# A change to a kernel

A Trainium2 kernel in raw Bass. Each change is traced through the code before it is run; then its result is given, and at the end why.

## The inputs

From the reference program:

~~~python
kernel_name = 'mk_gnn_preln_d1_gnn_r32_9c816e'
~~~

The reference program's inputs, by name, type and shape:

~~~text
x: float32 [3125, 128]
src: int32 [103125]
dst: int32 [103125]
edge_attr_16: float32 [103125, 16]
L0_gnn_W1: float32 [5, 256, 256]
L0_gnn_B1: float32 [5, 256]
L0_gnn_BNW: float32 [5, 256]
L0_gnn_BNB: float32 [5, 256]
L0_gnn_W2: float32 [5, 128, 256]
L0_gnn_B2: float32 [5, 128]
L0_gnn_EW: float32 [5, 128, 16]
L0_gnn_EB: float32 [5, 128]
~~~

## The kernel

This version passes the check below. Parts that the changes do not touch are left out, as marked.

~~~python
import concourse.bass as bass
from concourse import mybir
from contextlib import ExitStack
P = 128
N_NODES, D = 3125, 128
N_EDGES, EDGE_F = 103125, 16
HID = 2 * D
LAYERS = 5
EPS = 1e-5
NODE_TILES = -(-N_NODES // P)
LAST_ROWS = N_NODES - (NODE_TILES - 1) * P
REC = 1 + EDGE_F
EXACT = 256
GW = 6
SG = 3
SC = SG * GW
COLS = 25 * 7 * SC
STRIPS = COLS // SC
GROUPS = COLS // GW
CHUNKS = 7
CW = COLS // CHUNKS
CSTRIPS = CW // SC
T = 2
WIN = T * P
STEP = 8
AW = NODE_TILES * GW
SLOTS = 2
CNT_BANKS = 3
FIRSTS = -(-N_EDGES // WIN) - 1
LIN = (FIRSTS + 1) * WIN
PAIRS = LIN + WIN
FAR = 1 << 20
GB = 106
BLOCKS = -(-GROUPS // GB)
ROW_TILES = 33
RUN = 11
TILES = ROW_TILES * NODE_TILES
STEPS = -(-(-(-N_EDGES // P)) // RUN)
DW = 40
LEAD = 2
ATTR_PARTS = ((0, 2), (2, 6), (6, 12), (12, 18), (18, 25))
SELF_TILE = TILES
BATCH = 5
PAD_TILES = TILES + NODE_TILES
BATCHES = PAD_TILES // BATCH
UNITS = -(-NODE_TILES // 4)
UW = 4 * P
TERMS = 6
SK = TERMS * REC
PIECES = 2
LN_SCALE = 1024.0
TOP = 2.0 ** 14
ALU = mybir.AluOpType
ACT = mybir.ActivationFunctionType
F32, BF16, FP16, I32 = mybir.dt.float32, mybir.dt.bfloat16, mybir.dt.float16, mybir.dt.int32
AX = mybir.AxisListType
W1A, W2T, B1, BNW, BNB, B2 = 0, 256, 512, 514, 516, 518
WP_COLS = 646
W1B, EWB = 0, 256
MP_COLS = 256 + SK
PLUS1, S_A, S_B, M_A, M_B, EPSC, ZERO, STACK = 0, 1, 2, 3, 4, 5, 6, 8
C_COLS = STACK + SK
ds = bass.ds
STAGE, DST_AT, TAB_AT, X_AT, ATTR_AT = 616, 1640, 1706, 1772, 2028
COUNT_AT, KEYS_AT, KEYS_OUT_AT = 0, 8, 9
MOMENTS_AT, SD_AT, SHIFT_AT, NORM_AT = 18, 24, 26, 27
AGG0_AT, AGG0_SPAN = 74, 100
class Steps:
    def __init__(self, engine, sem, base=0):
        self.engine, self.sem, self.base, self.n = engine, sem, base, 0
    def then(self, ins):
        self.n += 1
        ins.then_inc(self.sem, 1)
        self.engine.wait_ge(self.sem, self.base + self.n)
def window_of(i, q):
    return P * (i // 3) + 43 * (i % 3) + 4 * q - 17
def last_step(c):
    return max(i for i in range(STEPS) if window_of(i, 0) < (c + 1) * CW)
def step_strip(i):
    return max(i - LEAD, 0)
# ... lines 81 to 89 left out
def agg0_steps(u):
    n = CHUNKS * NODE_TILES - NODE_TILES
    return [(j // NODE_TILES, j % NODE_TILES) for j in range(n) if AGG0_AT + j * AGG0_SPAN // n == u]
def gin_program(nc, x, first, dst_lin, pair_lin, src, dst, attr, consts, wpack, mpack, out, rest_dram):
    assert COLS % CHUNKS == 0 and CW % SC == 0 and CHUNKS % 2 == 1 and UNITS % 2 == 1
    assert SG * AW <= 512 and PAD_TILES % BATCH == 0 and TILES * P >= N_EDGES and STEPS * RUN <= TILES
    with ExitStack() as whole:
        def sem(name):
            return whole.enter_context(nc.semaphore(name))
        def sb(ctx, name, shape, dt):
            return ctx.enter_context(nc.sbuf_tensor(name, shape, dt))
        banks = [whole.enter_context(nc.psum_tensor(f"bank{i}", [P, 512], F32)) for i in range(8)]
        adj_t = sb(whole, "adj", [P, NODE_TILES * COLS], BF16)
        adj = adj_t[:, :].rearrange("p (k c) -> p k c", k=NODE_TILES)
        hp_t = sb(whole, "h_pieces", [P, NODE_TILES * PIECES * D], FP16)
        hp = hp_t[:, :].rearrange("p (k s f) -> p k s f", k=NODE_TILES, s=PIECES)
        h1 = sb(whole, "h1", [P, 2, COLS], F32)
        agg0 = h1[:, 1, :]
        s6 = sb(whole, "edge_sums", [SK, COLS], BF16)
        cst = sb(whole, "const_rows", [P, C_COLS], F32)
        wp = sb(whole, "weights", [P, WP_COLS], F32)
        mp = h1[:, 0, COLS - MP_COLS:COLS]
        ident = sb(whole, "ident", [P, P], BF16)
        flag = sb(whole, "flag", [1, 1], I32)
        def units(view, u):
            return view[:, 4 * u:min(4 * u + 4, NODE_TILES)]
        def rest_view(c):
            return h1[:, 0, :].bitcast(BF16)[:, ds(c * (2 * CW), CW)]
        l_c = sem("consts_loaded")
        l_wp = sem("weights_loaded")
        l_mp = sem("edge_weights_loaded")
        hp_done = sem("h_pieces_done")
        with ExitStack() as ctx:
            key_a = sb(ctx, "key_a", [P, BLOCKS * GB, T, 2], BF16)
            tot = sb(ctx, "counted", [P, STRIPS], F32)
            iota_a = sb(ctx, "iota_a", [P, AW], BF16)
            iota_lo = sb(ctx, "iota_lo", [P, P], BF16)
# ... lines 127 to 138 left out
            def carver():
                cut = [0]
                def carve(n, dt=BF16):
                    a = cut[0]
                    cut[0] += n if dt == BF16 else 2 * n
                    assert cut[0] <= 2 * (COLS - MP_COLS)
                    v = h1_words[:, a:cut[0]]
                    return v if dt == BF16 else v.bitcast(dt)
                return carve
# ... lines 148 to 161 left out
            def row_st(b):
                return words[0:GB, 3 * b, s0:s0 + WIN]
            def hi_st(b):
                return words[0:GB, 3 * b, s0 + WIN:s0 + 2 * WIN]
            def pair_st(b):
                return words[0:GB, 3 * b + 1, s0:s0 + 2 * WIN]
            def rel_st(b):
                return wordsf[0:GB, 3 * b + 2, s0:s0 + WIN]
            def lo_st(b):
                return adj[0:GB, 3 * b + 2, STAGE + 2 * WIN:STAGE + 3 * WIN]
            def a_st(b):
                return adj[0:GB, 3 * b + 2, STAGE + 3 * WIN:STAGE + 4 * WIN]
            first_i = words[:, 3 * BLOCKS, s0:s0 + FIRSTS]
            def less_st(b):
                return wordsf[0:GB, 3 * BLOCKS + 1 + b, s0:s0 + FIRSTS]
# ... lines 177 to 215 left out
            s_mv = sem("ln_moments")
            s_sd = sem("ln_deviation")
            s_sh = sem("ln_shift_made")
            s_y = sem("ln_normalised")
            s_hi = sem("ln_high_piece")
            s_own = sem("own_edges_added")
            s_agg0 = sem("first_layer_chunk")
            s_agg0_ev = sem("first_layer_chunk_out")
            s_tot = sem("counted_reduced")
            s_all = sem("counted_summed")
            cnt_ps, att_ps, stack_ps, agg0_ps = banks[0:CNT_BANKS], banks[3:5], banks[5], banks[6:8]
            PIECES_OWN = diag_pieces()
            def out_view(u):
                return adj[:, :, ds(u * SC, SC)].rearrange("p k (g m) -> p g k m", g=SG)
            def bank_view(b):
                return cnt_ps[b][:, 0:SG * AW].rearrange("p (g k m) -> p g k m", g=SG, m=GW)
            def equal(out, values, key, n, j):
                pairs = values[:, 0:n].rearrange("p (c t) -> p c t", t=2)
                return nc.vector.tensor_tensor(out.rearrange("p (j c t) -> p j c t", j=j, t=2),
                                               pairs.unsqueeze(1).to_broadcast([P, j, n // 2, 2]),
                                               key.unsqueeze(2).to_broadcast([P, j, n // 2, 2]), ALU.is_equal)
            def agg0_products(k, c, bank, stop):
                for s in range(PIECES):
                    last = nc.tensor.matmul(bank[:, 0:CW], hp[:, k, s, :], adj[:, k, ds(c * CW, CW)],
                                            start=(k == 0 and s == 0), stop=stop and s == PIECES - 1)
                return last
            def stack(w):
                return nc.tensor.matmul(stack_ps[0:SK, 0:w], cst[0:REC, STACK:STACK + SK], sums[:, 0:w],
                                        start=True, stop=True, skip_group_check=True)
            def take_off(diag, w):
                return nc.tensor.matmul(stack_ps[0:SK, 0:w], diag[:, :], piece[:, 0:w], start=False, stop=True,
                                        skip_group_check=True)
            def stacked_out(out, w):
                return nc.scalar.activation(out, stack_ps[0:SK, 0:w], ACT.Identity, bias=cst[0:SK, PLUS1:PLUS1 + 1])
            with nc.Block() as block:
                @block.sync
                def _(sp):
                    sp.dma_start(first_i, first.partition_broadcast(P)).then_inc(s_first, 16)
                    sp.dma_start(cst[:, :], consts).then_inc(l_c, 16)
                    def attr_rows(m):
                        a, b = ATTR_PARTS[m]
                        sp.dma_start(attr_i[:, a:b, :],
                                     attr[:, a * ROW_TILES * REC:b * ROW_TILES * REC].rearrange(
                                         "p (k x) -> p k x", k=b - a)).then_inc(s_attr[m], 16)
                    sp.wait_ge(s_row[0], 16)
                    sp.dma_start(dst_st, dst[:, 0:TILES].rearrange("p (k t) -> p k t", k=NODE_TILES)).then_inc(s_dst, 16)
                    attr_rows(0)
                    sp.wait_ge(s_pair[0], 16)
                    for m in range(1, len(ATTR_PARTS)):
                        attr_rows(m)
                    sp.dma_start(wp[:, :], wpack[0]).then_inc(l_wp, 16)
                    sp.dma_start(mp, mpack[0]).then_inc(l_mp, 16)
                @block.gpsimd
                def _(pool):
                    nc.gpsimd.iota(thr[:, :], [[GW * GB, BLOCKS]], base=0, channel_multiplier=GW,
                                   allow_small_or_imprecise_dtypes=True).then_inc(s_thr, 1)
                    nc.gpsimd.memset(x_st[:, NODE_TILES - 1, :], 0.0).then_inc(s_zero, 1)
                    nc.gpsimd.memset(ident[:, :], 0.0).then_inc(s_ident0, 1)
                    nc.gpsimd.memset(ones[:, :], 1.0)
                    nc.gpsimd.iota(iota_a[:, :].rearrange("p (k m) -> p k m", m=GW), [[STEP, NODE_TILES], [1, GW]], base=0,
                                   channel_multiplier=0, allow_small_or_imprecise_dtypes=True)
                    nc.gpsimd.iota(iota_lo[:, :], [[1, P]], base=0, channel_multiplier=0,
                                   allow_small_or_imprecise_dtypes=True)
                    nc.gpsimd.iota(iota_d, [[1, DW]], base=0, channel_multiplier=0,
                                   allow_small_or_imprecise_dtypes=True).then_inc(s_iota, 1)
                    pool.wait_ge(s_ident0, 1)
                    nc.gpsimd.affine_select(out=ident[:, :], in_=ident[:, :], compare_op=ALU.not_equal, fill=1.0,
                                            base=0, pattern=[[-1, P]], channel_multiplier=1).then_inc(s_ident, 1)
                    def rows(b):
                        pool.wait_ge(s_lidx, 1 if b == 0 else 2)
                        nc.gpsimd.indirect_dma_start(row_st(b), None, dst_lin.rearrange("(r w) -> r w", w=WIN),
                                                     bass.IndirectOffsetOnAxis(row_i[0:GB, b:b + 1], 0)
                                                     ).then_inc(s_row[b], 16)
                    def pairs(b):
                        pool.wait_ge(s_start, b + 1)
                        nc.gpsimd.indirect_dma_start(pair_st(b), None, pair_lin,
                                                     bass.IndirectOffsetOnAxis(start_i[0:GB, b:b + 1], 0)
                                                     ).then_inc(s_pair[b], 16)
                    def low_piece(i):
                        pool.wait_ge(s_hi, i + 1)
                        nc.gpsimd.tensor_tensor(units(hp, i)[:, :, 1, :], units(x_st, i), units(hp, i)[:, :, 0, :],
                                                ALU.subtract).then_inc(hp_done, 1)
                    def add_own(n):
                        k, a, b = PIECES_OWN[n]
                        pool.wait_ge(s_ev, -(-b // SC))
                        nc.gpsimd.tensor_tensor(adj[:, k, a:b], adj[:, k, a:b], ident[:, a - k * P:b - k * P],
                                                ALU.add).then_inc(s_own, 1)
                    rows(0)
                    nc.gpsimd.iota(tab.rearrange("p k (r q) -> p k r q", r=3), [[P, NODE_TILES], [43, 3], [4, RUN]],
                                   base=-17, channel_multiplier=0,
                                   allow_small_or_imprecise_dtypes=True).then_inc(s_tab, 1)
                    pairs(0)
                    for b in range(1, BLOCKS):
                        rows(b)
                    for b in range(1, BLOCKS):
                        pairs(b)
                    n = 0
                    for u in range(STRIPS):
                        if u >= NORM_AT + 4 and (u - NORM_AT) % 4 == 0 and (u - NORM_AT) // 4 <= UNITS:
                            low_piece((u - NORM_AT) // 4 - 1)
                        while n < len(PIECES_OWN) and PIECES_OWN[n][2] <= (u + 1) * SC:
                            add_own(n)
                            n += 1
                    assert n == len(PIECES_OWN)
                    pool.wait_ge(s_own, len(PIECES_OWN))
                @block.vector
                def _(dve):
                    V = nc.vector
                    steps = Steps(dve, s_chain)
                    def dst_one_hots(i):
                        if i >= SLOTS:
                            dve.wait_ge(s_step, i - 1)
                        k, t = i // 3, (i % 3) * RUN
                        V.tensor_tensor(dst_oh[:, i % SLOTS, :].rearrange("p (q w) -> p q w", q=RUN),
                                        iota_d.unsqueeze(1).to_broadcast([P, RUN, DW]),
                                        rel_d[:, k, t:t + RUN].unsqueeze(2).to_broadcast([P, RUN, DW]),
                                        ALU.is_equal).then_inc(s_doh, 1)
                    def starts(b):
                        dve.wait_ge(s_row[b], 16)
                        steps.then(V.tensor_scalar(rel_st(b), row_st(b), thr[0:GB, b:b + 1], None, ALU.is_lt, ALU.add,
                                                   accum_out=count2[0:GB, b:b + 1]))
                        V.scalar_tensor_tensor(start_i[0:GB, b:b + 1], count1[0:GB, b:b + 1], float(WIN),
                                               count2[0:GB, b:b + 1], ALU.mult, ALU.add).then_inc(s_start, 1)
                    def keys(b):
                        dve.wait_ge(s_pair[b], 16)
                        pair = pair_st(b).rearrange("p (e c) -> p e c", c=2)
                        V.tensor_scalar(hi_st(b), pair[:, :, 0], 7, 3, ALU.logical_shift_right, ALU.logical_shift_left)
                        steps.then(V.tensor_scalar(rel_st(b), pair[:, :, 1], thr[0:GB, b:b + 1], -1.0, ALU.subtract, ALU.max))
                        V.scalar_tensor_tensor(lo_st(b), hi_st(b), -float(P // STEP), pair[:, :, 0], ALU.mult,
                                               ALU.add).then_inc(s_key, 1)
                        V.scalar_tensor_tensor(a_st(b), rel_st(b), float(GW), hi_st(b), ALU.min, ALU.add).then_inc(s_key, 1)
# ... lines 347 to 374 left out
                    for u in range(STRIPS):
# ... lines 376 to 388 left out
                                keys(b)
                        if MOMENTS_AT <= u < MOMENTS_AT + 5:
                            for k in range(5 * (u - MOMENTS_AT), 5 * (u - MOMENTS_AT) + 5):
                                last = V.bn_aggr(ln_mv[:, k, :], ln_stats[:, k, :])
                            if u == MOMENTS_AT + 4:
                                last.then_inc(s_mv, 1)
                        if u == SHIFT_AT:
                            dve.wait_ge(s_sd, 1)
                            steps.then(V.reciprocal(ln_inv, ln_sd))
                            steps.then(V.tensor_scalar(ln_rstd, ln_inv, LN_SCALE, None, ALU.mult))
                            V.scalar_tensor_tensor(ln_shift, ln_mv[:, :, 0], -1.0, ln_rstd, ALU.mult, ALU.mult
                                                   ).then_inc(s_sh, 1)
                    dve.wait_ge(s_ev, STRIPS)
                    V.tensor_reduce(totp[:, :], tot[:, :], AX.X, ALU.add).then_inc(s_tot, 1)
                    dve.wait_ge(s_s6, CHUNKS)
                    V.tensor_reduce(deg_stat[:, 0:1], s6[0:1, :], AX.X, ALU.add)
                    steps.then(V.tensor_reduce(deg_stat[:, 1:2], s6[0:1, :], AX.X, ALU.max))
                    V.tensor_scalar(deg_stat[:, 2:3], deg_stat[:, 0:1], float(N_EDGES + COLS), None, ALU.not_equal)
                    steps.then(V.tensor_scalar(deg_stat[:, 3:4], deg_stat[:, 1:2], float(EXACT), None, ALU.is_ge))
                    dve.wait_ge(s_all, 1)
# ... lines 409 to 413 left out
                def _(pe):
# ... lines 415 to 425 left out
                    def counts(u):
                        pe.wait_ge(s_oh, u + 1)
                        if u >= CNT_BANKS:
                            pe.wait_ge(s_ev, u - CNT_BANKS + 1)
                        lo, a = lo_oh[:, u % SLOTS, :], a_oh[:, u % SLOTS, :]
                        for g in range(SG):
# ... lines 432 to 467 left out
                    for u in range(STRIPS):
# ... lines 469 to 487 left out
                        for c, k in agg0_steps(u):
                            if k == 0:
                                pe.wait_ge(s_own, sum(b <= (c + 1) * CW for _, _, b in PIECES_OWN))
                                pe.wait_ge(hp_done, UNITS)
                                if c >= 2:
                                    pe.wait_ge(s_agg0_ev, c - 1)
                            last = agg0_products(k, c, agg0_ps[c % 2], k == NODE_TILES - 1)
                            if k == NODE_TILES - 1:
                                last.then_inc(s_agg0, 1)
                    c = CHUNKS - 1
                    pe.wait_ge(s_own, len(PIECES_OWN))
                    pe.wait_ge(s_agg0_ev, c - 1)
                    for k in range(NODE_TILES):
                        last = agg0_products(k, c, agg0_ps[c % 2], k == NODE_TILES - 1)
                        if k == NODE_TILES // 2:
                            pe.wait_ge(s_tot, 1)
                            nc.tensor.matmul(stack_ps[0:1, 0:1], totp[:, :], ones[:, :], start=True, stop=True,
                                             skip_group_check=True).then_inc(s_all, 1)
                    last.then_inc(s_agg0, 1)
                @block.scalar
                def _(act):
                    def keys_out(b):
                        act.wait_ge(s_tr, b + 1)
                        for n, out in enumerate((key_lo, key_a)):
                            src_ps = agg0_ps[b % 2][:, n * T * GB:(n + 1) * T * GB].rearrange("p (j g) -> p g j", j=T)
                            nc.scalar.activation(out[:, b * GB:(b + 1) * GB], src_ps.unsqueeze(3).to_broadcast([P, GB, T, 2]),
                                                 ACT.Copy).then_inc(s_kout, 1)
                    def normalise(k):
                        nc.scalar.activation(x_st[:, k, :], x_st[:, k, :], ACT.Relu, bias=ln_shift[:, k:k + 1],
                                             scale=ln_rstd[:, k:k + 1]).then_inc(s_y, 1)
                    def high_piece(i):
                        act.wait_ge(s_y, min(4 * i + 4, NODE_TILES))
                        nc.scalar.activation(units(hp, i)[:, :, 0, :], units(x_st, i), ACT.Copy).then_inc(s_hi, 1)
                    def chunk_out(c):
                        act.wait_ge(s_agg0, c + 1)
                        nc.scalar.activation(agg0[:, c * CW:(c + 1) * CW], agg0_ps[c % 2][:, 0:CW],
                                             ACT.Copy).then_inc(s_agg0_ev, 1)
# ... lines 525 to 530 left out
                    for u in range(STRIPS):
                        act.wait_ge(s_cnt, u + 1)
                        nc.scalar.activation(out_view(u), bank_view(u % CNT_BANKS), ACT.Copy,
                                             accum_out=tot[:, u:u + 1]).then_inc(s_ev, 1)
                        for b in range(1, BLOCKS):
                            if u == KEYS_OUT_AT + 2 * b:
# ... lines 537 to 592 left out
            s_gcnt = sem("general_batch_counted")
            s_gev = sem("general_strip_evacuated")
            s_grest = sem("general_rest_made")
            s_gst = sem("general_rest_stored")
            s_gstack = sem("general_stack_written")
            s_gpc = sem("general_stack_piece_out")
            s_gs6 = sem("general_edge_sum_pieces")
            s_gload = sem("general_rest_loaded")
            s_gfree = sem("general_rest_buffer_free")
            s_gagg = sem("general_chunk")
            s_gagg_ev = sem("general_chunk_out")
            GCHAIN = 3
            with nc.If(general > 0):
                with nc.Block() as block:
                    @block.sync
                    def _(sp):
                        def load(t):
                            sp.dma_start(g_src, src[:, ds(t * BATCH, BATCH)]).then_inc(s_gw, 16)
                            sp.dma_start(g_d, dst[:, ds(t * BATCH, BATCH)]).then_inc(s_gw, 16)
                            sp.dma_start(g_attr, attr[:, ds(t * (BATCH * REC), BATCH * REC)]).then_inc(s_gw, 16)
                        with sp.Fori(0, STRIPS) as u:
                            load(0)
                            with sp.Fori(1, BATCHES) as t:
                                sp.wait_ge(s_gcnt, u * BATCHES + t)
                                load(t)
                            sp.wait_ge(s_grest, u + 1)
                            sp.dma_start(rest_dram.rearrange("p (k c) -> p k c", k=NODE_TILES)[:, :, ds(u * SC, SC)],
                                         rest.rearrange("p (k m) -> p k m", k=NODE_TILES)).then_inc(s_gst, 16)
                        sp.wait_ge(s_gst, 16 * STRIPS)
                        with sp.Fori(0, CHUNKS) as c:
                            with sp.Fori(0, NODE_TILES) as k:
                                sp.wait_ge(s_gfree, c * NODE_TILES + k + 1)
                                sp.dma_start(rest_view(0), rest_dram[:, ds(k * COLS + c * CW, CW)]).then_inc(s_gload, 16)
                    @block.gpsimd
                    def _(pool):
                        nc.gpsimd.iota(g_first, [[GW, SG]], base=0, channel_multiplier=0,
                                       allow_small_or_imprecise_dtypes=True)
                        nc.gpsimd.iota(g_iota, [[1, SC]], base=0, channel_multiplier=0,
                                       allow_small_or_imprecise_dtypes=True).then_inc(s_gset, 1)
                    @block.vector
                    def _(dve):
                        V = nc.vector
                        dve.wait_ge(s_gset, 1)
                        with dve.Fori(0, STRIPS) as u:
                            with dve.Fori(0, BATCHES) as t:
                                steps = Steps(dve, s_gch, (u * BATCHES + t) * GCHAIN)
                                dve.wait_ge(s_gw, (u * BATCHES + t + 1) * 48)
                                three = [P, SG, BATCH]
                                V.tensor_scalar(g_hi, g_src, 7, 3, ALU.logical_shift_right, ALU.logical_shift_left)
                                steps.then(V.tensor_tensor(g_rel, g_d.unsqueeze(1).to_broadcast(three),
                                                           g_first.unsqueeze(2).to_broadcast(three), ALU.subtract))
                                V.scalar_tensor_tensor(g_klo, g_hi.unsqueeze(2).to_broadcast([P, BATCH, 2]), -float(P // STEP),
                                                       g_src.unsqueeze(2).to_broadcast([P, BATCH, 2]), ALU.mult, ALU.add)
                                steps.then(V.tensor_scalar(g_clip, g_rel, -1.0, float(GW), ALU.max, ALU.min))
                                for g in range(SG):
                                    last = V.tensor_tensor(g_ka[:, g], g_clip[:, g].unsqueeze(2).to_broadcast([P, BATCH, 2]),
                                                           g_hi.unsqueeze(2).to_broadcast([P, BATCH, 2]), ALU.add)
                                steps.then(last)
                                equal(g_lo, iota_lo, g_klo, P, BATCH)
                                equal(g_a, iota_a, g_ka.rearrange("p g j t -> p (g j) t"), AW, SG * BATCH)
                                V.tensor_tensor(g_dst.rearrange("p (j w) -> p j w", j=BATCH),
                                                g_iota.unsqueeze(1).to_broadcast([P, BATCH, SC]),
                                                g_rel[:, 0].unsqueeze(2).to_broadcast([P, BATCH, SC]),
                                                ALU.is_equal).then_inc(s_goh, 1)
                                assert steps.n == GCHAIN
                                dve.wait_ge(s_gcnt, u * BATCHES + t + 1)
                            V.tensor_scalar(g_first, g_first, float(SC), None, ALU.add).then_inc(s_gnext, 1)
                            dve.wait_ge(s_gev, u + 1)
                            for g in range(SG):
                                last = V.tensor_tensor(
                                    rest.rearrange("p (k g m) -> p g k m", g=SG, m=GW)[:, g],
                                    bank_view(0)[:, g], out_view(u)[:, g], ALU.subtract)
                            last.then_inc(s_grest, 1)
                            dve.wait_ge(s_gnext, u + 1)
                            dve.wait_ge(s_gst, (u + 1) * 16)
                    @block.tensor
                    def _(pe):
                        def batch(u, t, first_batch):
                            pe.wait_ge(s_goh, u * BATCHES + t + 1)
                            for g in range(SG):
                                for j in range(BATCH):
                                    n = g * BATCH + j
                                    nc.tensor.matmul(cnt_ps[0][:, g * AW:(g + 1) * AW], g_lo[:, j * P:(j + 1) * P],
                                                     g_a[:, n * AW:(n + 1) * AW], start=(first_batch and n == 0),
                                                     stop=(j == BATCH - 1), skip_group_check=True)
                            for j in range(BATCH):
                                last = nc.tensor.matmul(att_ps[0][0:REC, 0:SC], g_attr[:, j * REC:(j + 1) * REC],
                                                        g_dst[:, j * SC:(j + 1) * SC], start=(first_batch and j == 0),
                                                        stop=(j == BATCH - 1), skip_group_check=True)
                            last.then_inc(s_gcnt, 1)
                        with pe.Fori(0, STRIPS) as u:
                            batch(u, 0, True)
                            with pe.Fori(1, BATCHES) as t:
                                batch(u, t, False)
                            pe.wait_ge(s_gev, u + 1)
                            stack(SC).then_inc(s_gstack, 1)
                            pe.wait_ge(s_gpc, 2 * u + 1)
                            take_off(diag_a, SC).then_inc(s_gstack, 1)
                            pe.wait_ge(s_gpc, 2 * u + 2)
                            take_off(diag_b, SC).then_inc(s_gstack, 1)
                            pe.wait_ge(s_grest, u + 1)
                            pe.wait_ge(s_gs6, u + 1)
                        pe.sem_inc(s_gfree, 1)
                        with pe.Fori(0, CHUNKS) as c:
                            for k in range(NODE_TILES):
                                agg0_products(k, c, agg0_ps[0], False)
                            for k in range(NODE_TILES):
                                pe.wait_ge(s_gload, (c * NODE_TILES + k + 1) * 16)
                                for s in range(PIECES):
                                    last = nc.tensor.matmul(agg0_ps[0][:, 0:CW], hp[:, k, s, :], rest_view(0), start=False,
                                                            stop=(k == NODE_TILES - 1 and s == PIECES - 1))
                                last.then_inc(s_gfree, 1)
                            pe.wait_ge(s_gfree, (c + 1) * NODE_TILES + 1)
                            nc.tensor.sem_inc(s_gagg, 1)
                            pe.wait_ge(s_gagg_ev, c + 1)
                    @block.scalar
                    def _(act):
                        with act.Fori(0, STRIPS) as u:
                            act.wait_ge(s_gcnt, (u + 1) * BATCHES)
                            nc.scalar.activation(out_view(u), bank_view(0), ACT.Copy)
                            nc.scalar.activation(sums[:, 0:SC], att_ps[0][0:REC, 0:SC], ACT.Copy).then_inc(s_gev, 1)
                            act.wait_ge(s_gstack, 3 * u + 1)
                            stacked_out(piece[:, 0:SC], SC).then_inc(s_gpc, 1)
                            act.wait_ge(s_gstack, 3 * u + 2)
                            stacked_out(piece[:, 0:SC], SC).then_inc(s_gpc, 1)
                            act.wait_ge(s_gstack, 3 * u + 3)
                            stacked_out(s6[:, ds(u * SC, SC)], SC).then_inc(s_gs6, 1)
                        with act.Fori(0, CHUNKS) as c:
                            act.wait_ge(s_gagg, c + 1)
                            nc.scalar.activation(agg0[:, ds(c * CW, CW)], agg0_ps[0][:, 0:CW], ACT.Copy).then_inc(s_gagg_ev, 1)
        with ExitStack() as ctx:
# ... lines 724 to 766 left out
            BN_STEPS = 4
            WSTEPS = 16
            def tiles_of(u):
                return 1 if u == UNITS - 1 else 4
            def rows_of(u):
                return LAST_ROWS if u == UNITS - 1 else P
            def unit_view(half, u):
                k, r = tiles_of(u), rows_of(u)
                if u == UNITS - 1:
                    return aggT[0:r, half * D:(half + 1) * D].rearrange("p (k f) -> p k f", k=k)
                return h1[0:r, half, u * UW:u * UW + k * P].rearrange("p (k f) -> p k f", k=k)
            def w2_view(u):
                k, r = tiles_of(u), rows_of(u)
                return w2_ps[u % 2][0:r, 0:k * P].rearrange("p (k f) -> p k f", k=k)
            def hp_view(u, piece):
                k, r = tiles_of(u), rows_of(u)
                return hp[0:r, u * 4:u * 4 + k, piece, :]
            def later(l):
                return not (isinstance(l, int) and l == 0)
            with nc.Block() as block:
                @block.sync
                def _(sp):
                    def load_layer(l):
                        sp.wait_ge(hp_done, (l + 1) * UNITS)
                        sp.dma_start(mp, mpack[ds(l, 1)].rearrange("a p c -> (a p) c")).then_inc(l_mp, 16)
                        sp.dma_start(wp[:, :], wpack[ds(l, 1)].rearrange("a p c -> (a p) c")).then_inc(l_wp, 16)
                        with sp.If(general > 0):
                            with sp.Fori(0, CHUNKS) as c:
                                with sp.Fori(0, NODE_TILES) as k:
                                    sp.wait_ge(rest_free, ((l - 1) * CHUNKS + c) * NODE_TILES + k + 1)
                                    sp.dma_start(rest_view(c), rest_dram[:, ds(k * COLS + c * CW, CW)]
                                                 ).then_inc(rest_loaded, 16)
                    with sp.Fori(1, LAYERS) as l:
                        load_layer(l)
                    sp.wait_ge(agg_done, (LAYERS - 1) * CHUNKS)
                    sp.dma_start(x_res[:, 0:NODE_TILES - 1, :],
                                 x[0:(NODE_TILES - 1) * P, :].rearrange("(k p) f -> p k f", p=P)).then_inc(l_x, 16)
                    sp.dma_start(x_res[0:LAST_ROWS, NODE_TILES - 1, :],
                                 x[(NODE_TILES - 1) * P:N_NODES, :]).then_inc(l_x, 16)
                    for u in range(UNITS):
                        sp.wait_ge(o_done, u + 1)
                        if u < UNITS - 1:
                            sp.dma_start(out[u * UW:(u + 1) * UW, :].rearrange("(k p) f -> p k f", p=P),
                                         unit_view(1, u)).then_inc(o_st, 16)
                        else:
                            sp.dma_start(out[u * UW:N_NODES, :], aggT[0:LAST_ROWS, D:2 * D]).then_inc(o_st, 16)
                    sp.wait_ge(o_st, 16 * UNITS)
                @block.tensor
                def _(pe):
                    def aggregate(l, c, b):
                        n = (l - 1) * CHUNKS + c
                        if not (isinstance(c, int) and c < 2):
                            pe.wait_ge(agg_ev, n - 1)
                        def products(k, stop):
                            for s in range(PIECES):
                                last = nc.tensor.matmul(agg_ps[b][:, 0:CW], hp[:, k, s, :], adj[:, k, ds(c * CW, CW)],
                                                        start=(k == 0 and s == 0), stop=stop and s == PIECES - 1)
                            return last
                        for k in range(NODE_TILES - 1):
                            if isinstance(c, int) and c == 0 and k % 4 == 0:
                                pe.wait_ge(hp_done, l * UNITS + k // 4 + 1)
                            products(k, False)
                        if isinstance(c, int) and c == 0:
                            pe.wait_ge(hp_done, (l + 1) * UNITS)
                        with pe.If(general > 0):
                            for k in range(NODE_TILES):
                                pe.wait_ge(rest_loaded, (n * NODE_TILES + k + 1) * 16)
                                for s in range(PIECES):
                                    last = nc.tensor.matmul(agg_ps[b][:, 0:CW], hp[:, k, s, :], rest_view(c),
                                                            start=False, stop=False)
                                last.then_inc(rest_free, 1)
                            products(NODE_TILES - 1, True).then_inc(agg_done, 1)
                        with pe.Else():
                            products(NODE_TILES - 1, True).then_inc(agg_done, 1)
                    def hidden(l, c, b):
                        if isinstance(c, int) and c == 0:
                            pe.wait_ge(m_done, l + 1)
                            pe.wait_ge(w1_scaled, l + 1)
                        if not (isinstance(c, int) and c < 2):
                            pe.wait_ge(h1_ev, l * CHUNKS + c - 1)
                        for h in range(2):
# ... lines 848 to 855 left out
                    def edge_weights(l):
                        pe.wait_ge(l_mp, (l + 1) * 16)
                        nc.tensor.matmul(w2_ps[0][0:SK, 0:HID], mp[:, EWB:EWB + SK], mp[:, W1B:W1B + HID],
                                         start=True, stop=True).then_inc(m_ps, 1)
                    def bounds(l):
                        pe.wait_ge(uw_done, l + 1)
                        for h in range(2):
                            last = nc.tensor.matmul(w2_ps[1][:, 0:D], ones[:, :], uw[:, h * P:(h + 1) * P],
                                                    start=(h == 0), stop=(h == 1))
                        last.then_inc(bound, 1)
                    def project(l, u, final):
                        if u == 0 and not final:
                            pe.wait_ge(w2_scaled, l + 1)
                        pe.wait_ge(relu_done, l * UNITS + u + 1)
                        if u == 0:
                            pe.wait_ge(relu0_done, l + 1)
                        if u >= 2:
                            pe.wait_ge(t_done, l * UNITS + u - 1)
                        r = rows_of(u)
                        for j in range(tiles_of(u)):
# ... lines 876 to 910 left out
                def _(act):
                    def evac_agg(l, c, b):
                        n = (l - 1) * CHUNKS + c
                        act.wait_ge(agg_done, n + 1)
                        if not (isinstance(c, int) and c == 0):
                            act.wait_ge(w1_done, (l * CHUNKS + c) * 2)
                        nc.scalar.activation(aggT[:, 0:CW], agg_ps[b][:, 0:CW], ACT.Copy).then_inc(agg_ev, 1)
                    def evac_h1(l, c, b):
                        for h in range(2):
                            if isinstance(c, int) and c == CHUNKS - 1 and h == 1:
                                act.wait_ge(st_last, l + 1)
                            else:
                                act.wait_ge(st_done, l * (2 * CHUNKS - 1) + 2 * c + h + 1)
                            last = nc.scalar.activation(h1[:, h, ds(c * CW, CW)], w1_ps[b][h][:, 0:CW], ACT.Identity,
                                                        bias=wp[:, B1 + h:B1 + h + 1])
                        last.then_inc(h1_ev, 1)
                    def relu(l, u):
                        for h in range(1 if u == 0 else 2):
                            v = h1[:, h, u * UW:min((u + 1) * UW, COLS)]
                            last = nc.scalar.activation(v, v, ACT.Relu, bias=shift[:, h:h + 1], scale=scale[:, h:h + 1])
                        last.then_inc(relu_done, 1)
                    def normalise(l, final):
                        act.wait_ge(mv_done, l + 1)
                        nc.scalar.activation(sd[:, :], mv[:, :, 1], ACT.Sqrt, bias=cst[:, EPSC:EPSC + 1]).then_inc(sd_done, 1)
                        act.wait_ge(bn_ready, l + 1)
                        for u in range(UNITS + 2):
                            if u < UNITS:
                                relu(l, u)
                            if u >= 2 and not final:
                                act.wait_ge(t_done, l * UNITS + u - 1)
                                nc.scalar.activation(hp_view(u - 2, 0), unit_view(0, u - 2), ACT.Relu).then_inc(hi_done, 1)
                    def layer(l, final):
                        act.wait_ge(l_wp, (l + 1) * 16)
                        evac_agg(l, 0, 0)
                        with act.Fori(0, CHUNKS // 2) as i:
                            evac_agg(l, 2 * i + 1, 1)
                            evac_h1(l, 2 * i, 0)
                            evac_agg(l, 2 * i + 2, 0)
                            evac_h1(l, 2 * i + 1, 1)
                        evac_h1(l, CHUNKS - 1, 0)
                        normalise(l, final)
                    for c in range(CHUNKS):
                        evac_h1(0, c, c % 2)
                    normalise(0, False)
                    with act.Fori(1, LAYERS - 1) as l:
                        layer(l, False)
                    layer(LAYERS - 1, True)
                @block.gpsimd
                def _(pool):
                    nc.gpsimd.memset(ones[:, :], 1.0).then_inc(ones_done, 1)
                @block.vector
                def _(dve):
                    V = nc.vector
                    def absolute(out, v):
                        return V.scalar_tensor_tensor(out, v, -1.0, v, ALU.mult, ALU.max)
                    def weights(l, final):
# ... lines 967 to 987 left out
                        steps.then(absolute(parts, w2))
                        V.tensor_tensor(parts, parts, ub.unsqueeze(2).to_broadcast([P, 2, D]), ALU.mult).then_inc(uw_done, 1)
                        return steps
                    def scale_of_bound(l, steps):
# ... lines 992 to 999 left out
                    def scale_weights(l, steps):
                        b2 = wp[:, B2:B2 + D]
                        w2 = wp[:, W2T:W2T + HID].rearrange("p (h f) -> p h f", h=2)
                        steps.then(V.tensor_scalar(row[:, 0, :], row[:, 3, :], TOP, None, ALU.mult))
                        steps.then(V.tensor_tensor(b2, b2, row[:, 0, :], ALU.mult))
                        steps.then(V.tensor_tensor(w2, w2, row[:, 0:1, :].to_broadcast([P, 2, D]), ALU.mult))
                    def scale_back(l, steps):
                        steps.then(V.tensor_scalar(row[:, 3, :], row[:, 2, :], 1.0 / TOP, None, ALU.mult))
                        steps.then(V.tensor_tensor(row[:, 1, :], row[:, 3, :], ident[:, :], ALU.mult))
                        V.tensor_reduce(inv[:, 0:1], row[:, 1, :], AX.X, ALU.add).then_inc(w2_scaled, 1)
                    def statistics(l, c, b, last=False):
                        cols = N_NODES - (CHUNKS - 1) * CW if last else CW
                        for h in range(2):
                            dve.wait_ge(w1_done, (l * CHUNKS + c) * 2 + h + 1)
                            V.bn_stats(stats[:, h, ds(c * 6, 6)], w1_ps[b][h][:, 0:cols]
                                       ).then_inc(st_last if last and h == 1 else st_done, 1)
                    def bn(l):
                        statistics(l, CHUNKS - 1, 0, True)
# ... lines 1018 to 1027 left out
                        steps.then(V.tensor_tensor(ms, mean_b, scale, ALU.mult))
                        V.tensor_tensor(shift, wp[:, BNB:BNB + 2], ms, ALU.subtract).then_inc(bn_ready, 1)
                        v = h1[:, 1, 0:UW]
                        dve.wait_ge(h1_ev, (l + 1) * CHUNKS)
                        dve.wait_ge(bn_ready, l + 1)
                        steps.then(V.tensor_scalar(v, v, scale[:, 1:2], shift[:, 1:2], ALU.mult, ALU.add))
                        V.tensor_scalar(v, v, 0.0, None, ALU.max).then_inc(relu0_done, 1)
                        assert steps.n == BN_STEPS
                    def add_bias(l, u):
                        k, r = tiles_of(u), rows_of(u)
                        dve.wait_ge(w2_done, l * UNITS + u + 1)
                        V.tensor_tensor(unit_view(0, u), w2_view(u),
                                        wp[0:r, B2:B2 + D].unsqueeze(1).to_broadcast([r, k, D]), ALU.add).then_inc(t_done, 1)
                    def low_piece(l, u):
                        dve.wait_ge(hi_done, l * UNITS + u + 1)
                        V.scalar_tensor_tensor(hp_view(u, 1), unit_view(0, u), 0.0, hp_view(u, 0), ALU.max,
                                               ALU.subtract).then_inc(hp_done, 1)
                    def residual(l, u):
                        k, r = tiles_of(u), rows_of(u)
                        dve.wait_ge(t_done, l * UNITS + u + 1)
                        V.tensor_tensor(unit_view(1, u), unit_view(0, u), x_res[0:r, 4 * u:4 * u + k, :],
                                        ALU.add).then_inc(o_done, 1)
                    def layer(l, final):
# ... lines 1051 to 1069 left out
def kernel(x, src, dst, edge_attr_16, L0_gnn_W1, L0_gnn_B1, L0_gnn_BNW, L0_gnn_BNB, L0_gnn_W2, L0_gnn_B2,
# ... lines 1071 to 1074 left out
    def by_tile(a, fill, own=None):
        a = np.asarray(a)
        pad = np.full((PAD_TILES * P,) + a.shape[1:], fill, a.dtype)
        pad[:N_EDGES] = a
        if own is not None:
            pad[SELF_TILE * P:SELF_TILE * P + N_NODES] = own
        return np.ascontiguousarray(np.moveaxis(pad.reshape((PAD_TILES, P) + a.shape[1:]), 1, 0))
# ... lines 1082 to 1119 left out
    ins = [nc.dram_tensor(n, a.shape, mybir.dt.from_np(a.dtype), kind="ExternalInput").ap() for n, a in arrays.items()]
    out = nc.dram_tensor("out", (N_NODES, D), F32, kind="ExternalOutput").ap()
    def scratch(name, shape, dt):
        return nc.dram_tensor(name, shape, dt, kind="Internal").ap()
# ... lines 1124 to 1127 left out
~~~

## The check

Each version is built for the chip and then run in the instruction-level simulator with its race detector on. The run must end, and the outputs must be finite and agree with the reference within bounds. A version can fail by a data race, a semaphore race, a deadlock, NaN or inf, wrong values, a read of memory that it has not written, or a refusal by the build. The simulator fills memory that was never written with NaN and refuses most reads of bytes that still belong to an earlier tile.

## Change 1, to the kernel above

~~~diff
--- before.py
+++ after.py
@@ -48,6 +48,7 @@
 TERMS = 6
 SK = TERMS * REC
 PIECES = 2
+UPPER = 64
 LN_SCALE = 1024.0
 TOP = 2.0 ** 14
 ALU = mybir.AluOpType
@@ -111,6 +112,10 @@
         mp = h1[:, 0, COLS - MP_COLS:COLS]
         ident = sb(whole, "ident", [P, P], BF16)
         flag = sb(whole, "flag", [1, 1], I32)
+        def half_of(s):
+            return hp[UPPER * s:UPPER * s + LAST_ROWS, NODE_TILES - 1, 0, :]
+        def pieces_of(k):
+            return range(PIECES if k < NODE_TILES - 1 else 1)
         def units(view, u):
             return view[:, 4 * u:min(4 * u + 4, NODE_TILES)]
         def rest_view(c):
@@ -219,6 +224,7 @@
             s_y = sem("ln_normalised")
             s_hi = sem("ln_high_piece")
             s_own = sem("own_edges_added")
+            s_copy = sem("last_tile_copied")
             s_agg0 = sem("first_layer_chunk")
             s_agg0_ev = sem("first_layer_chunk_out")
             s_tot = sem("counted_reduced")
@@ -235,9 +241,9 @@
                                                pairs.unsqueeze(1).to_broadcast([P, j, n // 2, 2]),
                                                key.unsqueeze(2).to_broadcast([P, j, n // 2, 2]), ALU.is_equal)
             def agg0_products(k, c, bank, stop):
-                for s in range(PIECES):
+                for s in pieces_of(k):
                     last = nc.tensor.matmul(bank[:, 0:CW], hp[:, k, s, :], adj[:, k, ds(c * CW, CW)],
-                                            start=(k == 0 and s == 0), stop=stop and s == PIECES - 1)
+                                            start=(k == 0 and s == 0), stop=stop and s == pieces_of(k)[-1])
                 return last
             def stack(w):
                 return nc.tensor.matmul(stack_ps[0:SK, 0:w], cst[0:REC, STACK:STACK + SK], sums[:, 0:w],
@@ -265,6 +271,12 @@
                         attr_rows(m)
                     sp.dma_start(wp[:, :], wpack[0]).then_inc(l_wp, 16)
                     sp.dma_start(mp, mpack[0]).then_inc(l_mp, 16)
+                    for c in range(CHUNKS):
+                        sp.wait_ge(s_own, sum(b <= (c + 1) * CW for _, _, b in PIECES_OWN))
+                        sp.wait_ge(s_ev, (c + 1) * CSTRIPS)
+                        sp.dma_start(adj[UPPER:UPPER + LAST_ROWS, NODE_TILES - 1, c * CW:(c + 1) * CW],
+                                     adj[0:LAST_ROWS, NODE_TILES - 1, c * CW:(c + 1) * CW]).then_inc(s_copy, 16)
+                    sp.wait_ge(s_copy, 16 * CHUNKS)
                 @block.gpsimd
                 def _(pool):
                     nc.gpsimd.iota(thr[:, :], [[GW * GB, BLOCKS]], base=0, channel_multiplier=GW,
@@ -311,7 +323,7 @@
                         pairs(b)
                     n = 0
                     for u in range(STRIPS):
-                        if u >= NORM_AT + 4 and (u - NORM_AT) % 4 == 0 and (u - NORM_AT) // 4 <= UNITS:
+                        if u >= NORM_AT + 4 and (u - NORM_AT) % 4 == 0 and (u - NORM_AT) // 4 < UNITS:
                             low_piece((u - NORM_AT) // 4 - 1)
                         while n < len(PIECES_OWN) and PIECES_OWN[n][2] <= (u + 1) * SC:
                             add_own(n)
@@ -392,6 +404,10 @@
                                 last = V.bn_aggr(ln_mv[:, k, :], ln_stats[:, k, :])
                             if u == MOMENTS_AT + 4:
                                 last.then_inc(s_mv, 1)
+                        if u == NORM_AT + 4 * UNITS + 1:
+                            dve.wait_ge(s_hi, UNITS)
+                            V.tensor_tensor(half_of(1), x_st[0:LAST_ROWS, NODE_TILES - 1, :], half_of(0),
+                                            ALU.subtract).then_inc(hp_done, 1)
                         if u == SHIFT_AT:
                             dve.wait_ge(s_sd, 1)
                             steps.then(V.reciprocal(ln_inv, ln_sd))
@@ -491,6 +507,8 @@
                                 pe.wait_ge(hp_done, UNITS)
                                 if c >= 2:
                                     pe.wait_ge(s_agg0_ev, c - 1)
+                            if k == NODE_TILES - 1:
+                                pe.wait_ge(s_copy, 16 * (c + 1))
                             last = agg0_products(k, c, agg0_ps[c % 2], k == NODE_TILES - 1)
                             if k == NODE_TILES - 1:
                                 last.then_inc(s_agg0, 1)
@@ -498,6 +516,8 @@
                     pe.wait_ge(s_own, len(PIECES_OWN))
                     pe.wait_ge(s_agg0_ev, c - 1)
                     for k in range(NODE_TILES):
+                        if k == NODE_TILES - 1:
+                            pe.wait_ge(s_copy, 16 * CHUNKS)
                         last = agg0_products(k, c, agg0_ps[c % 2], k == NODE_TILES - 1)
                         if k == NODE_TILES // 2:
                             pe.wait_ge(s_tot, 1)
@@ -598,6 +618,7 @@
             s_gpc = sem("general_stack_piece_out")
             s_gs6 = sem("general_edge_sum_pieces")
             s_gload = sem("general_rest_loaded")
+            s_gcopy = sem("general_last_tile_copied")
             s_gfree = sem("general_rest_buffer_free")
             s_gagg = sem("general_chunk")
             s_gagg_ev = sem("general_chunk_out")
@@ -619,6 +640,12 @@
                             sp.dma_start(rest_dram.rearrange("p (k c) -> p k c", k=NODE_TILES)[:, :, ds(u * SC, SC)],
                                          rest.rearrange("p (k m) -> p k m", k=NODE_TILES)).then_inc(s_gst, 16)
                         sp.wait_ge(s_gst, 16 * STRIPS)
+                        sp.wait_ge(s_gev, STRIPS)
+                        last_rest = rest_dram[:, (NODE_TILES - 1) * COLS:NODE_TILES * COLS]
+                        sp.dma_start(last_rest[UPPER:UPPER + LAST_ROWS, :], last_rest[0:LAST_ROWS, :]).then_inc(s_gcopy, 16)
+                        sp.dma_start(adj[UPPER:UPPER + LAST_ROWS, NODE_TILES - 1, :],
+                                     adj[0:LAST_ROWS, NODE_TILES - 1, :]).then_inc(s_gcopy, 16)
+                        sp.wait_ge(s_gcopy, 32)
                         with sp.Fori(0, CHUNKS) as c:
                             with sp.Fori(0, NODE_TILES) as k:
                                 sp.wait_ge(s_gfree, c * NODE_TILES + k + 1)
@@ -692,15 +719,16 @@
                             take_off(diag_b, SC).then_inc(s_gstack, 1)
                             pe.wait_ge(s_grest, u + 1)
                             pe.wait_ge(s_gs6, u + 1)
+                        pe.wait_ge(s_gcopy, 32)
                         pe.sem_inc(s_gfree, 1)
                         with pe.Fori(0, CHUNKS) as c:
                             for k in range(NODE_TILES):
                                 agg0_products(k, c, agg0_ps[0], False)
                             for k in range(NODE_TILES):
                                 pe.wait_ge(s_gload, (c * NODE_TILES + k + 1) * 16)
-                                for s in range(PIECES):
+                                for s in pieces_of(k):
                                     last = nc.tensor.matmul(agg0_ps[0][:, 0:CW], hp[:, k, s, :], rest_view(0), start=False,
-                                                            stop=(k == NODE_TILES - 1 and s == PIECES - 1))
+                                                            stop=(k == NODE_TILES - 1))
                                 last.then_inc(s_gfree, 1)
                             pe.wait_ge(s_gfree, (c + 1) * NODE_TILES + 1)
                             nc.tensor.sem_inc(s_gagg, 1)
@@ -818,9 +846,9 @@
                         if not (isinstance(c, int) and c < 2):
                             pe.wait_ge(agg_ev, n - 1)
                         def products(k, stop):
-                            for s in range(PIECES):
+                            for s in pieces_of(k):
                                 last = nc.tensor.matmul(agg_ps[b][:, 0:CW], hp[:, k, s, :], adj[:, k, ds(c * CW, CW)],
-                                                        start=(k == 0 and s == 0), stop=stop and s == PIECES - 1)
+                                                        start=(k == 0 and s == 0), stop=stop and s == pieces_of(k)[-1])
                             return last
                         for k in range(NODE_TILES - 1):
                             if isinstance(c, int) and c == 0 and k % 4 == 0:
@@ -831,7 +859,7 @@
                         with pe.If(general > 0):
                             for k in range(NODE_TILES):
                                 pe.wait_ge(rest_loaded, (n * NODE_TILES + k + 1) * 16)
-                                for s in range(PIECES):
+                                for s in pieces_of(k):
                                     last = nc.tensor.matmul(agg_ps[b][:, 0:CW], hp[:, k, s, :], rest_view(c),
                                                             start=False, stop=False)
                                 last.then_inc(rest_free, 1)
@@ -1040,7 +1068,8 @@
                                         wp[0:r, B2:B2 + D].unsqueeze(1).to_broadcast([r, k, D]), ALU.add).then_inc(t_done, 1)
                     def low_piece(l, u):
                         dve.wait_ge(hi_done, l * UNITS + u + 1)
-                        V.scalar_tensor_tensor(hp_view(u, 1), unit_view(0, u), 0.0, hp_view(u, 0), ALU.max,
+                        low = hp_view(u, 1) if u < UNITS - 1 else half_of(1).unsqueeze(1)
+                        V.scalar_tensor_tensor(low, unit_view(0, u), 0.0, hp_view(u, 0), ALU.max,
                                                ALU.subtract).then_inc(hp_done, 1)
                     def residual(l, u):
                         k, r = tiles_of(u), rows_of(u)
~~~

### Trace

1. Hunks in order.
 - `UPPER = 64`.
 - `half_of(s)` is `hp[64*s:64*s+53, 24, 0, :]`, and `pieces_of(k)` gives one piece for k = 24. LAST_ROWS = 3125 − 24·128 = 53.
 - New semaphore `s_copy`.
 - `agg0_products` loops over `pieces_of(k)`.
 - SP, first block: seven DMAs copy adj rows 0–52 of tile 24 to rows 64–116, one per 450-column chunk, each adding 16 to `s_copy`, then a wait for 112.
 - Pool: `low_piece` runs for units 0–5 only.
 - DVE at u = 27+28+1 = 56: writes `half_of(1)` and increments `hp_done`.
 - PE: waits `s_copy` ≥ 16·(c+1) before k = 24, and 112 for the last chunk.
 - General path: `s_gcopy`, two copies (DRAM to DRAM, and adj), a PE wait for 32, and `pieces_of`.
 - Later layers: `products` and the rest loop use `pieces_of`; DVE `low_piece` writes `half_of(1)` for unit 6.

2. The arithmetic of the folding. One 128-row product for tile 24 now carries high rows 0–52 and low rows 64–116, against adj rows duplicated at 64–116. Rows 53–63 and 117–127 of `hp[:, 24, 0, :]` should add nothing. `memset(x_st[:, NODE_TILES - 1, :], 0.0)` zeroes that tile before x arrives. A zero row has mean 0, so `ln_shift` is 0 and Relu gives 0; `high_piece(6)` writes all 128 rows. Later layers write only 0–52 and 64–116, so the gaps stay zero. `stop` follows `pieces_of(k)[-1]`, which is 0 for k = 24, and the general loop's `stop=(k == NODE_TILES - 1)` has a single s there. The sum is the same as before.

3. The new DVE write at u = 56. Inputs are `x_st[0:53, 24, :]` and `half_of(0)`, both SBUF and both starting at partition 0, so the two inputs share a quadrant. The output starts at 64, with 53 rows, ending at 116. `dve.wait_ge(s_hi, UNITS)` needs seven `high_piece` increments; the seventh follows `s_y` ≥ 25, so the data is written. Could the `high_piece(6)` write over all rows land after the low half? The same wait settles that order.

4. Does x_st survive until u = 56? It occupies adj columns 1772–2027. ACT reaches column 1772 at strip 98 (98·18 = 1764). PE waits for `hp_done` ≥ 7 at u = 74, before strip 98 is counted, so the DVE read is finished first. Could the DVE block at u = 56 starve ACT? The strip of `high_piece(6)` is in lines left out; the former Pool call for it stood at u = 55, and the new place is one strip later. Nothing printed makes a cycle.

5. `hp_done` count: Pool gives 6 and DVE gives 1, total 7. The only first-block wait needs 7, so all increments are required whichever order they take. The second block starts at 7 and DVE adds seven in each layer but the last, as before. `hp_view(6, 1)` has neither writer nor reader among the printed lines.

6. The copy's source bytes. For c = 0 SP waits for `s_ev` ≥ 25, and 25·18 = 450 columns. For c = 3 it is 100 strips, 1800 columns. For c = 6 it is 175 strips, 3150 columns. The `s_own` count covers pieces ending inside the chunk; `diag_pieces` is left out, but PE uses the same expression for c < 6. ACT has by then overwritten the staging bytes in those columns. The 53-row destination ends at 116. No access leaves the tensor.

7. Could PE be stuck on `s_copy`? Chunk c's k = 24 is j = 25c+24, at strip 74 + 2j//3: strip 90 for c = 0, 106 for c = 1, 123 for c = 2, 173 for c = 5. The copies need `s_ev` of 25, 50, 75 and 150 respectively. Each is reachable earlier, and SP waits on nothing that comes later in PE, so there is no cycle.

8. Is a wait for 16·(c+1) met only by copies 0 to c? All seven DMAs use one semaphore: `.then_inc(s_copy, 16)`. Between copy c and copy c+1 SP waits only for `s_own` and `s_ev`; it never waits for `s_copy` until `16 * CHUNKS` after the loop. Copy 1 may issue once `s_ev` is 50, near strip 50. PE's wait for 16 comes at strip 90, so nothing makes copy 1 follow that wait. By strip 90 copy 2 (`s_ev` 75) may also be out. Increments from copies 0, 1 and 2 can all meet the wait for 16.

9. Would same-queue order close this? The Trainium skill's DMA page says completion is not FIFO per issuing engine, and that two DMAs in flight on one semaphore let a wait for 16·(k+1) pass before DMA k has landed. It also says that on HWDGE the sequencer posts the unused 16 − k increments at once. With 53 partitions outermost, the largest divisor up to 16 is 1, so 15 of the 16 arrive immediately. Copies 0 and 1 both issued give 30 with no data landed, and a wait for 16 passes. Strips of delay make that unlikely in time but do not order it.

10. How do other DMA counters behave? `s_attr[m]`, `s_row[b]` and `s_pair[b]` have one semaphore per transfer. `s_gw` is waited for whole groups of 48, and the next load follows `s_gcnt`. `rest_loaded` is serialised by `rest_free`. So `s_copy` is the first printed counter with intermediate waits over transfers that may overlap. The final waits for 112 need every increment and are sound.

11. General path. `s_gst` 16·175 and `s_gev` 175 precede both copies, and both `s_gcopy` waits ask for the full 32, so either finishing order is harmless. PE's `wait_ge(s_gcopy, 32)` precedes its reads of adj; SP's precedes the loads of `rest_dram`.

12. Later layers. `half_of(1).unsqueeze(1)` is [53, 1, 128], matching `unit_view(0, 6)` and `hp_view(6, 0)`. The DVE write follows `hi_done`, in the same place as the former low piece, and PE's `hp_done` ≥ (l+1)·7 precedes k = 24.

13. Weighing. Values, zero rows, operand shapes and progress hold. The one fault is `s_copy`: for c = 0 to 4 the wait can be met by increments of a later copy, on every schedule as far as declared ordering goes. A consequent data race on adj rows 64–116 has the same root, but the ambiguous wait is met first. The forecast is a semaphore race; the remaining doubt is whether the detector treats transfers of one queue as finishing in order.

Verdict before the run: it fails with a semaphore race (chance of passing: 14 in 100).

### Result

The version failed with a semaphore race.

~~~text
SemaphoreRace: PE (I-3037) waits for semaphore $151 last_tile_copied >= 16, which can be met by SP (I-66) (incremented it to 16) and also by SP (I-72) (incremented it to 48): on hardware the wait may pass after either.
~~~

## Trying a fix

Step 8 found this: PE (I-3037) waits for `s_copy` >= 16; SP (I-66), reaching 16, is copy 0 and SP (I-72), reaching 48, likely copy 2. The repair must order each copy behind its predecessor's full count; a wait inside the SP loop does that without further semaphores.

~~~diff
--- before.py
+++ after.py
@@ -277,5 +277,5 @@
                         sp.dma_start(adj[UPPER:UPPER + LAST_ROWS, NODE_TILES - 1, c * CW:(c + 1) * CW],
                                      adj[0:LAST_ROWS, NODE_TILES - 1, c * CW:(c + 1) * CW]).then_inc(s_copy, 16)
-                    sp.wait_ge(s_copy, 16 * CHUNKS)
+                        sp.wait_ge(s_copy, 16 * (c + 1))
                 @block.gpsimd
                 def _(pool):
~~~

SP now issues copy c+1 only after `s_copy` has reached 16·(c+1), so its increments follow all those that PE's wait counts. The last pass still waits for 112. SP waits only for a copy it has already issued, so no cycle arises, and the semaphore count is unchanged. The `s_gcopy` pair has only full waits for 32. The remaining risk is a second fault, such as wrong values from the gap rows, hidden behind the first. Chance of passing: 88 in 100.

The patched version passed the check.

The run confirms that waiting for each copy inside the loop clears the failure; the patched version was not run on a chip. It cures the fault and gives up overlap between the seven copies. "The repair must order each copy" is too strong: one semaphore per copy would also serve. "SP waits only for a copy it has already issued" holds for the added wait alone: the loop also waits for `s_own` and `s_ev`, for which step 7 argues that no cycle arises.

## Why change 1 failed

By the Trainium skill's DMA page, transfers in flight that share one semaphore let a wait pass before the earlier one has landed. Among such transfers, an uncounted increment is safe only when ordered after the wait or after the increments that the wait counted. For PE's wait for 16, the increments of copies 1 and 2 were ordered after neither. Before the change no such copy existed: tile 24's products read rows that engines had written, behind `s_own`. A chip could feed PE stale rows 64–116; not run.

The trace in hindsight. Steps 8 and 9 decided it, and their numbers recount, as do strips 90, 106, 123 and 173 in step 7. Step 13's range c = 0 to 4 also holds: copy 6 needs `s_ev` at 175, which lies behind PE's strip-173 wait for copy 5. The result settles that step's doubt for this wait: the checker does not take the increments of these SP copies as landing in order. The patched version's pass is consistent with steps 2, 4 and 6, which lean partly on lines left out (the moments, the `x_st` carving, `diag_pieces`).

To carry over. When a change adds a loop of DMAs that all increment one semaphore and a consumer waits for intermediate multiples of 16, check that every increment which a wait does not count is ordered after that wait or after the increments that it counts, or that each transfer has its own semaphore. A wait by the issuing engine for the earlier count before each new issue is one way; queue order does not supply it.
